# A change to a kernel

A Trainium2 kernel in raw Bass. Each change is traced through the code before it is run; then its result is given, and at the end why.

## The inputs

From the reference program:

~~~python
kernel_name = 'mk_prb_d1_jaxref_r4_178328'
_drawn_inputs = setup_inputs
def setup_inputs(seed: int=0):
    np.random.seed(seed)
    _w = jnp.asarray
    def _L0_attn_setup():
        import jax, jax.numpy as jnp
        import numpy as np
        B, T, C = (64, 64, 256)
        N_HEAD, HEAD_SIZE, KV_RANK = (16, 64, 128)
        BLOCK_SIZE = 64
        key = jax.random.key(seed)
        ks = jax.random.split(key, 5)
        HD = N_HEAD * HEAD_SIZE
        def init(k, shape):
            fan_in = shape[0]
            bound = 1.0 / np.sqrt(fan_in)
            return jax.random.uniform(k, shape, jnp.float32, -bound, bound)
        return {'x': jax.random.normal(ks[0], (B, T, C), jnp.float32), 'w_kv_down': init(ks[1], (C, KV_RANK)), 'w_kv_up': init(ks[2], (KV_RANK, 2 * HD)), 'w_q': init(ks[3], (C, HD)), 'w_out': init(ks[4], (HD, C))}
    _L0_attn_in = _L0_attn_setup()
    def _L0_ffn_setup():
        import jax, jax.numpy as jnp
        import numpy as np
        H = 256
        I = 128
        E = 8
        K = 2
        SI = I * 2
        B, S = (2, 256)
        def _mlp(x, gw, uw, dw):
            return jax.nn.silu(x @ gw.T) * (x @ uw.T) @ dw.T
        key = jax.random.key(seed)
        ks = jax.random.split(key, 9)
        s = 0.02
        return {'x': jax.random.normal(ks[0], (B, S, H), jnp.float32), 'gate_w': jax.random.normal(ks[1], (E, H), jnp.float32) * s, 'lb_bias': jnp.zeros((E,), jnp.float32), 'expert_gate_w': jax.random.normal(ks[2], (E, I, H), jnp.float32) * s, 'expert_up_w': jax.random.normal(ks[3], (E, I, H), jnp.float32) * s, 'expert_down_w': jax.random.normal(ks[4], (E, H, I), jnp.float32) * s, 'shared_gate_w': jax.random.normal(ks[5], (SI, H), jnp.float32) * s, 'shared_up_w': jax.random.normal(ks[6], (SI, H), jnp.float32) * s, 'shared_down_w': jax.random.normal(ks[7], (H, SI), jnp.float32) * s}
    _L0_ffn_in = _L0_ffn_setup()
    _d = {'L0_attn_x': _L0_attn_in['x'], 'L0_attn_w_kv_down': _L0_attn_in['w_kv_down'], 'L0_attn_w_kv_up': _L0_attn_in['w_kv_up'], 'L0_attn_w_q': _L0_attn_in['w_q'], 'L0_attn_w_out': _L0_attn_in['w_out'], 'L0_ffn_gate_w': _L0_ffn_in['gate_w'], 'L0_ffn_lb_bias': _L0_ffn_in['lb_bias'], 'L0_ffn_expert_gate_w': _L0_ffn_in['expert_gate_w'], 'L0_ffn_expert_up_w': _L0_ffn_in['expert_up_w'], 'L0_ffn_expert_down_w': _L0_ffn_in['expert_down_w'], 'L0_ffn_shared_gate_w': _L0_ffn_in['shared_gate_w'], 'L0_ffn_shared_up_w': _L0_ffn_in['shared_up_w'], 'L0_ffn_shared_down_w': _L0_ffn_in['shared_down_w']}
    _x0 = _d['L0_attn_x']
    _d['L0_attn_x'] = jax.random.normal(jax.random.fold_in(jax.random.key(seed), 1), (8, 512, 256), dtype=_x0.dtype)
    del _x0
    return _d
def setup_inputs(seed=0):
    import zlib
    import numpy as np
    out = dict(_drawn_inputs(seed))
    spreads = {'L0_ffn_lb_bias': (0.0, 0.8)}
    factors = {'L0_attn_w_q': 32.606,
     'L0_ffn_gate_w': 7.838,
     'L0_ffn_expert_gate_w': 6.781,
     'L0_ffn_expert_up_w': 6.696,
     'L0_ffn_expert_down_w': 6.707,
     'L0_ffn_shared_gate_w': 3.38,
     'L0_ffn_shared_up_w': 3.345,
     'L0_ffn_shared_down_w': 3.349,
     'L0_attn_w_kv_down': 4.183,
     'L0_attn_w_kv_up': 3.732,
     'L0_attn_w_out': 3.748}
    for name, (base, spread) in spreads.items():
        noise = np.random.default_rng([zlib.crc32(name.encode()), seed]).standard_normal(out[name].shape)
        drawn = base * np.exp(spread * noise) if base else spread * noise
        out[name] = jnp.asarray(drawn.astype(out[name].dtype))
    for name, factor in factors.items():
        out[name] = (out[name] * factor).astype(out[name].dtype)
    return out
~~~

## The kernel

This version passes the check below. Parts that the changes do not touch are left out, as marked.

~~~python
from contextlib import ExitStack
import concourse.bass as bass
from concourse import mybir
F32 = mybir.dt.float32
F32R = mybir.dt.float32r
BF16 = mybir.dt.bfloat16
U32 = mybir.dt.uint32
ALU = mybir.AluOpType
ACT = mybir.ActivationFunctionType
AX = mybir.AxisListType
NBATCH = 8
T = 512
C = 256
NH = 16
NE = 8
NW = NE + 2
EPS = 1e-5
MB = 512
NBLK = 23
TOKENS = NBATCH * T
NHT = NBATCH * NH
PT_AT = [0, 512, 1152, 1024]
PT_Z = 896
PT_W = 1408
P_AT = [0, 128, 384, 768]
SPLIT_ORDER = [NE, NE + 1] + list(range(NE))
ROUTE_SUMS = 23
ROUTE_GAP = 12
ROUTE_OPS = 60
class Waits:
    def __init__(self, engine):
        self.engine = engine
        self.made = {}
    def wait_ge(self, sem, value):
        if value > self.made.get(id(sem), 0):
            self.made[id(sem)] = value
            self.engine.wait_ge(sem, value)
def work_order():
    ticks = [[]]
    def put(*piece):
        ticks[-1].append(piece)
    def tick(n=1):
        for _ in range(n):
            ticks.append([])
    jobs, timed_jobs, items, groups = {}, {}, [], []
    def at_time(start, *piece):
        timed_jobs.setdefault(int(start // 1), []).append((start % 1, piece))
    def at(s, *piece):
        jobs.setdefault(s, []).append(piece)
    for i in range(NW):
# ... lines 51 to 53 left out
    for b in range(NBATCH):
        s = 16 * b
        if b:
            at(s - 5 if b > 1 else s - 4, "xs_load", b)
        at_time(s - 3 if b else s - 4, "latent", b)
        at(s + 4, "acc_load", b)
    at(-4, "split_w", "k")
    at(-3, "split_w", "v")
    for P in range(NHT // 2):
        at_time(2 * P - 3 + (-0.2 if P else -1), "query", P)
        at_time(2 * P - 3 + (0.2 if P else 0), "key", P)
    for Gr in range(NHT // 4):
        at(4 * Gr - 2, "value", Gr, 0)
        at(4 * Gr - 1, "value", Gr, 1)
    def norm_jobs(b):
        at(b, "norm_rows", b, 0)
        at(b, "norm_rows", b, 1)
        at(b, "gate_columns", b - 1)
# ... lines 72 to 86 left out
    plan.sort(key=lambda x: x[0])
# ... lines 88 to 138 left out
    for s in range(min(list(jobs) + list(timed_jobs)), last + 1):
        steps = []
        if s >= NHT - 1:
            tick(8)
        if -1 <= s < NHT - 1:
            steps += [("scores", s + 1, j) for j in range(3)]
        if 1 <= s <= NHT:
            steps.append(("attend", s - 1))
        if 0 <= s < NHT:
# ... lines 148 to 154 left out
        fill.sort(key=lambda x: x[0])
        for i, piece in enumerate(steps):
# ... lines 157 to 178 left out
def attention_moe_kernel(nc, x, w_q, w_kvd, w_kvu, w_out, gate_w, lb_bias, w_moe, consts, out):
    ctx = ExitStack()
    with ctx:
        def sb(name, shape, dt=F32):
            return ctx.enter_context(nc.sbuf_tensor(name, shape, dt))
        def new_sem(name):
            return ctx.enter_context(nc.semaphore("s_" + name))
# ... lines 186 to 197 left out
        xg = sb("xg", [128, 2, 2, 512], F32R)
        lat = sb("lat", [128, 2, 512], F32R)
        vv = sb("vv", [128, 2, 4, 4, 128], F32R)
        qk = sb("qk", [128, 2, 2, 512], F32R)
        stk = sb("stk", [128, 2, 2, 3, 512], F32R)
        pp = sb("pp", [128, 2, 1280])
        ptH = sb("ptH", [128, PT_W], F32R)
        ptL = sb("ptL", [128, PT_W], F32R)
        rb = sb("rb", [128, 512])
# ... lines 207 to 210 left out
        hf = sb("hf", [128, 2, 512])
        hh = sb("hh", [128, 3, 2, 512], F32R)
        ident = sb("ident", [128, 128])
        identb = sb("identb", [128, 128], BF16)
        maskb = sb("maskb", [128, 256], BF16)
        gw = sb("gw", [128, 2, 8])
        gwH = sb("gwH", [128, 2, 8], F32R)
        gwL = sb("gwL", [128, 2, 8], F32R)
# ... lines 219 to 222 left out
        ve = sb("ve", [128, 4])
        half = sb("half", [128, 4])
        rstd = sb("rstd", [128, 4])
        nmax = sb("nmax", [128, 2, 4])
        rs = sb("rs", [128, 4, 8])
        rr = sb("rr", [128, 4, 8])
        rx = sb("rx", [128, 512])
# ... lines 230 to 236 left out
        PS = [ctx.enter_context(nc.psum_tensor(f"PS{i}", [128, 512], F32)) for i in range(8)]
        xs_d = nc.dram_tensor("xs_scratch", [NBATCH, 128, 2048], F32)
        wm_d = nc.dram_tensor("wm_scratch", [NW * 128, 1536], F32)
        xn_d = nc.dram_tensor("xn_scratch", [TOKENS, C], F32)
        id_d = nc.dram_tensor("id_scratch", [NBLK * MB, 1], F32)
        y_d = nc.dram_tensor("y_scratch", [NBLK * MB, C], F32)
        part_d = nc.dram_tensor("part_scratch", [TOKENS, C], F32)
        d_xin = [new_sem(f"d_xin{i}") for i in range(2)]
        d_ident, d_mask, d_gw, d_lb, d_kc, d_idz = (new_sem("d_" + n) for n in ("ident", "mask", "gw", "lb", "kc", "idz"))
# ... lines 246 to 250 left out
        d_tri, d_ids, d_idl = new_sem("d_tri"), new_sem("d_ids"), new_sem("d_idl")
        d_wmraw = new_sem("d_wmraw")
        d_wmd = [new_sem(f"d_wmd{i}") for i in range(2)]
        d_stk = [[new_sem(f"d_stk{i}{h}") for h in range(2)] for i in range(2)]
        d_acc = [new_sem(f"d_acc{i}") for i in range(2)]
        d_ring_s = [new_sem(f"d_ring_s{i}") for i in range(3)]
        d_ring_r = [new_sem(f"d_ring_r{i}") for i in range(3)]
# ... lines 258 to 263 left out
        p_S, p_T, p_rb, p_PV, p_out, p_bt, p_gu, p_dn = (
            new_sem("p_" + n) for n in ("S", "T", "rb", "PV", "out", "bt", "gu", "dn"))
        a_whi, a_xth, a_lgr, a_sig, a_lat, a_q, a_k, a_v, a_exp, a_pt, a_rb, a_yb, a_yh, a_wo = (
            new_sem("a_" + n) for n in ("whi", "xth", "lgr", "sig", "lat", "q", "k", "v", "exp", "pt", "rb", "yb", "yh",
                                        "wo"))
        a_wm, a_bt, a_tanh, a_hh, a_ys = (new_sem("a_" + n) for n in ("wm", "bt", "tanh", "hh", "ys"))
        v_cst, v_wlo, v_st, v_mv, v_xn, v_xtl, v_lg, v_ro, v_tot, v_tokens, v_lat, v_q, v_k, v_v = (
            new_sem("v_" + n) for n in ("cst", "wlo", "st", "mv", "xn", "xtl", "lg", "ro", "tot", "tokens", "lat", "q",
                                        "k", "v"))
        v_max, v_pt, v_rr, v_rx, v_ya, v_wo, v_wm, v_bt, v_sg, v_h, v_add, v_fx = (
            new_sem("v_" + n) for n in ("max", "pt", "rr", "rx", "ya", "wo", "wm", "bt", "sg", "h", "add", "fx"))
# ... lines 275 to 277 left out
        def walk():
            for i in range(len(ticks)):
                for lag in range(12, -1, -1):
                    if i >= lag:
                        for piece in ticks[i - lag]:
                            yield (lag, piece[0]) + tuple(piece[1:]) + (0,) * (3 - len(piece))
# ... lines 284 to 291 left out
        whi_at = {n: i + 1 for i, n in enumerate(("d", "q0", "q1", "k", "v"))}
# ... lines 293 to 298 left out
        def last_add(b):
            return max(fixed[b, 0], fixed[b, 1])
        def split_done(i):
            q = SPLIT_ORDER.index(i)
            return d_wmd[q % 2], 16 * (q // 2 + 1)
        def down_done(k):
            return 2 * group_of[k] + 2
        released_by = {
            "scores": lambda n, j: (a_exp, 4 * n + (2, 3, 4)[j]),
            "transposes": lambda n, j: (v_pt, 3 * n + j + 1),
            "norm_rows": lambda b, c: (v_xtl, 2 * b + c + 1),
            "gate_logits": lambda b, _: (a_lgr, b + 1),
# ... lines 311 to 325 left out
        takers = []
        for t in ticks:
            for piece in t:
                if piece[0] == "totals":
                    takers += [("totals", 0, 0), ("totals", 1, 0)]
                elif piece[0] in released_by:
                    takers.append((tuple(piece) + (0, 0))[:3])
        place = {piece: i for i, piece in enumerate(takers)}
        def bank(*piece):
            return PS[place[piece] % 8]
        def released(*piece):
            i = place[piece]
            if i < 8:
                return g_cst, 1
            before = takers[i - 8]
            return released_by[before[0]](*before[1:])
# ... lines 342 to 359 left out
        ROUTE = ["s", "w", "c0", "c1", "A", "tot", "pos", "tri"]
        yr = xg[:, :, :, :].rearrange("p a c n -> p (a c n)").bitcast(F32)
        def rv(name, n=256):
            i = 1024 + 256 * ROUTE.index(name)
            return acc_flat[:, i:i + n]
        def rv3(name):
            return rv(name).rearrange("p (t e) -> p t e", e=8)
        def wr_flat(i):
            return wr_all[:, 2048 * i:2048 * i + 2048]
        def x_in(b):
            return acc[:, 1 + b % 2, :, :]
        def xT_part(b, c):
            if b < 1:
                return xs[:, 0, c, :], xs[:, 1, c, :]
            w = wr_flat(b % 2)
            return w[:, c * 512:c * 512 + 512], w[:, 1024 + c * 512:1536 + c * 512]
        def xs_ready(b):
            return (v_xtl, 2) if b < 1 else (d_xs, 16 * b)
        def out_w(c):
            s = slice(c * 1024, c * 1024 + 1024)
            return (w_out[:, s],) + tuple(a[:, :, :].rearrange("p c n -> p (c n)")[:, s] for a in (woH, woL))
        def rows128(d):
            return d.rearrange("(t p) c -> p t c", p=128)
        def tile2(g):
            return g[:, :].rearrange("p (t n) -> p t n", t=2)
        def S_tiles(j):
            return (0, 1) if j == 0 else (j + 1,)
        def f32(a):
            return a.bitcast(F32)
        def sync_program(e):
            w = Waits(e)
            e.dma_start(x_in(0), rows128(x[0])).then_inc(d_xin[0], 16)
            e.dma_start(ident[:, :], consts[:, 0:128]).then_inc(d_ident, 16)
            e.dma_start(hf[:, 0, 0:256], consts[:, 128:384]).then_inc(d_mask, 16)
            e.dma_start(gw[:, :, :], gate_w).then_inc(d_gw, 16)
            e.dma_start(lb[:, :], lb_bias).then_inc(d_lb, 16)
            e.dma_start(kc[:, :], consts[:, 384:520]).then_inc(d_kc, 16)
            for name in ("d", "q0", "q1", "k", "v"):
                if name == "q0":
# ... lines 399 to 404 left out
            def moe_load(q):
                if q:
                    w.wait_ge(v_wm, q)
                else:
                    w.wait_ge(v_wlo, whi_at["v"])
                e.dma_start(xr_w, w_moe[SPLIT_ORDER[q]]).then_inc(d_wmraw, 16)
            for lag, kind, i, j in walk():
# ... lines 412 to 428 left out
                elif kind == "routing" and lag == 0:
                    w.wait_ge(v_lg, NBATCH)
                    w.wait_ge(p_xt, 2 * NBATCH)
                    for b in (NBATCH - 2, NBATCH - 1):
                        w.wait_ge(d_xn[b % 2], 16 * (b // 2 + 1))
                    e.dma_start(rv("tri", 128), consts[:, 520:648]).then_inc(d_tri, 16)
                elif kind == "tokens_load" and lag == 0:
                    w.wait_ge(d_ids, 16 * 64)
# ... lines 437 to 444 left out
                    e.dma_start(wm_d[r:r + 128, :], f32(hh_all[:, 1536 * s:1536 * s + 1536])).then_inc(d_wmd[s], 16)
                    if i + 1 < NW:
                        moe_load(i + 1)
                elif kind == "key" and lag == 4:
                    w.wait_ge(a_q, i + 1)
                    w.wait_ge(v_q, i + 1)
                    w.wait_ge(a_k, i + 1)
                    w.wait_ge(v_k, i + 1)
                    if i >= 2:
                        w.wait_ge(p_S, 4 * (2 * (i - 2) + 1) + 4)
                    for h in range(2):
                        d = stk[:, i % 2, h, :, :]
                        s = slice(64 * h, 64 * h + 64)
                        e.dma_start(f32(d[0:64, 0:2, :]), f32(qk[s, 0, :, :])).then_inc(d_stk[i % 2][h], 16)
                        e.dma_start(f32(d[64:128, 0:2, :]), f32(qk[s, 1, :, :])).then_inc(d_stk[i % 2][h], 16)
                        e.dma_start(f32(d[0:64, 2, :]), f32(qk[s, 1, 1, :])).then_inc(d_stk[i % 2][h], 16)
                        e.dma_start(f32(d[64:128, 2, :]), f32(qk[s, 0, 1, :])).then_inc(d_stk[i % 2][h], 16)
                elif kind == "acc_load" and lag == 0:
                    if i >= 2:
                        w.wait_ge(d_store[i % 2], 16 * (i // 2))
# ... lines 465 to 502 left out
                elif kind == "w_out" and lag == 0:
                    if i:
                        w.wait_ge(v_wo, 1)
                    else:
                        w.wait_ge(v_wlo, whi_at["k"])
                    e.dma_start(acc[:, 0, :, :].rearrange("p t n -> p (t n)"), out_w(i)[0]).then_inc(d_wout, 16)
            w.wait_ge(d_fstore, 16 * 5)
            w.wait_ge(d_store[0], 16 * 4)
            w.wait_ge(d_store[1], 16 * 4)
        def tensor_program(e):
            w = Waits(e)
            def three(o, pairs, first=True, last=True):
                for i, (aH, aL, bH, bL) in enumerate(pairs):
                    e.matmul(o, aH, bH, start=first and i == 0, stop=False)
                    e.matmul(o, aH, bL, start=False, stop=False)
                    done = e.matmul(o, aL, bH, start=False, stop=last and i == len(pairs) - 1)
                return done
            for lag, kind, i, j in walk():
                if lag:
                    continue
                if kind in released_by and kind != "totals":
                    g = bank(kind, i, j)
                    free = released(kind, i, j)
                if kind == "scores":
                    P, h = divmod(i, 2)
                    d = stk[:, P % 2, h, :, :]
                    kk, q1, q2 = d[:, 0, :], d[:, 1, :], d[:, 2, :]
                    w.wait_ge(d_stk[P % 2][h], 64 * (P // 2 + 1))
                    w.wait_ge(v_cst, 4)
                    w.wait_ge(*free)
                    for t in S_tiles(j):
                        n = max(256, 128 * (t + 1))
                        at = 256 if t == 1 else 0
                        o = g[:, at:at + n]
                        q = slice(128 * t, 128 * t + 128)
                        m = (g[:, at:at + 256], maskb[:, :]) if t == 0 else (g[:, at + 128 * t:at + 128 * t + 128],
                                                                            maskb[:, 0:128])
                        e.matmul(o, q1[:, q], kk[:, 0:n], start=True, stop=False)
                        e.matmul(o, q2[:, q], kk[:, 0:n], start=False, stop=False)
                        e.matmul(m[0], identb[:, :], m[1], start=False, stop=True).then_inc(p_S, 1)
                elif kind == "transposes":
                    w.wait_ge(*free)
                    for kt, q0, at in ([(j, j, 0)] if j < 2 else [(3, 3, 0), (2, 2, 128)]):
                        for t in range(q0, 4):
                            w.wait_ge(a_exp, 4 * i + t + 1)
                            o = g[:, at + 128 * (t - q0):at + 128 * (t - q0) + 128]
                            done = e.transpose(o, pp[:, i % 2, P_AT[t] + 128 * kt:P_AT[t] + 128 * kt + 128], ident[:, :])
                    done.then_inc(p_T, 1)
                elif kind == "attend":
                    Gr = i // 4
                    w.wait_ge(v_v, 2 * Gr + 2)
                    w.wait_ge(v_pt, 3 * i + 1)
                    w.wait_ge(*free)
                    for kt in range(4):
                        w.wait_ge(v_pt, 3 * i + min(kt, 2) + 1)
                        q0, at, n = ((0, 0, 512), (128, 512, 384), (256, 1152, 256), (256, 896, 256))[kt]
                        for m in (ptH, ptL):
                            done = e.matmul(g[:, q0:q0 + n], vv[:, Gr % 2, kt, i % 4, :], m[:, at:at + n],
                                            start=kt == 0 and m is ptH, stop=kt == 3 and m is ptL)
                    done.then_inc(p_PV, 1)
                elif kind == "recip_rows":
                    w.wait_ge(v_rx, i + 1)
                    w.wait_ge(*free)
                    for t in range(4):
                        s = slice(128 * t, 128 * t + 128)
                        done = e.transpose(g[:, s], rx[:, s], ident[:, :])
                    done.then_inc(p_rb, 1)
                elif kind == "query":
                    b, p = divmod(i, 8)
                    s = slice(p * 128, p * 128 + 128)
                    w.wait_ge(*xs_ready(b))
                    w.wait_ge(v_wlo, whi_at["q1"])
                    w.wait_ge(*free)
                    three(g[:, :], [(wqH[:, c, s], wqL[:, c, s], xs[:, 0, c, :], xs[:, 1, c, :])
                                    for c in range(2)]).then_inc(p_q, 1)
                elif kind == "key":
                    b, p = divmod(i, 8)
                    s = slice(p * 128, p * 128 + 128)
                    w.wait_ge(v_lat, b + 1)
                    w.wait_ge(v_wlo, whi_at["k"])
                    w.wait_ge(*free)
                    three(g[:, :], [(wkH[:, s], wkL[:, s], lat[:, 0, :], lat[:, 1, :])]).then_inc(p_k, 1)
                elif kind == "value":
# ... lines 586 to 674 left out
        def scalar_program(e):
            w = Waits(e)
            def copy(o, i):
                return e.activation(o, i, ACT.Copy)
            for lag, kind, i, j in walk():
                if kind == "split_w" and lag == 0:
                    raw, _, oH, _ = raw_w[i]
                    w.wait_ge(d_wraw[i], 16)
                    copy(oH, raw).then_inc(a_whi, 1)
                elif kind == "w_out" and lag == 12:
                    w.wait_ge(d_wout, 16 * i + 16)
                    copy(out_w(i)[1], acc[:, 0, :, :].rearrange("p t n -> p (t n)")).then_inc(a_wo, 1)
                elif kind == "split_moe" and lag == 5:
                    s = i % 2
                    w.wait_ge(d_wmraw, 16 * i + 16)
                    if i >= 2:
                        w.wait_ge(d_wmd[s], 16 * (i // 2))
                    copy(hh_all[:, 1536 * s:1536 * s + 768], xr_w).then_inc(a_wm, 1)
                elif kind == "norm_rows" and lag == 0:
                    w.wait_ge(p_xt, 2 * i + j + 1)
                    if i >= 3:
                        w.wait_ge(d_xsd[i % 2], 16 * ((i - 2 + 1) // 2) if i % 2 else 16 * ((i - 2) // 2))
                        w.wait_ge(p_lgt, i - 1)
                    copy(xT_part(i, j)[0], bank(kind, i, j)[:, :]).then_inc(a_xth, 1)
                elif kind == "gate_logits" and lag == 0:
                    w.wait_ge(p_lgt, i + 1)
                    if i:
                        w.wait_ge(p_lgc, i)
                    copy(hf[0:8, 1, :], bank(kind, i, j)[0:8, :]).then_inc(a_lgr, 1)
                elif kind == "routing" and lag == 0:
                    w.wait_ge(v_lg, NBATCH)
                    w.wait_ge(p_xt, 2 * NBATCH)
                    for b in (NBATCH - 2, NBATCH - 1):
                        w.wait_ge(d_xn[b % 2], 16 * (b // 2 + 1))
                    e.activation(rv("s"), lgf, ACT.Exp, scale=-1.0).then_inc(a_sig, 1)
                elif kind == "latent" and lag == 0:
                    w.wait_ge(p_lat, i + 1)
                    if i:
                        w.wait_ge(p_k, 8 * i)
                        w.wait_ge(p_v, 8 * i)
                    copy(lat[:, 0, :], bank(kind, i, j)[:, :]).then_inc(a_lat, 1)
                elif kind == "query" and lag == 0:
                    w.wait_ge(p_q, i + 1)
                    if i:
                        w.wait_ge(d_stk[(i - 1) % 2][0], 64 * ((i - 1) // 2 + 1))
                        w.wait_ge(d_stk[(i - 1) % 2][1], 64 * ((i - 1) // 2 + 1))
                    copy(qk[:, 0, 1, :], bank(kind, i, j)[:, :]).then_inc(a_q, 1)
                elif kind == "key" and lag == 0:
                    w.wait_ge(p_k, i + 1)
                    if i:
                        w.wait_ge(d_stk[(i - 1) % 2][0], 64 * ((i - 1) // 2 + 1))
                        w.wait_ge(d_stk[(i - 1) % 2][1], 64 * ((i - 1) // 2 + 1))
                    e.activation(qk[:, 0, 0, :], bank(kind, i, j)[:, :], ACT.Copy, scale=0.125).then_inc(a_k, 1)
                elif kind == "value" and lag == 0:
                    w.wait_ge(p_v, 2 * i + j + 1)
                    if i >= 2:
                        w.wait_ge(p_PV, 4 * (i - 2) + 4)
                    copy(vv[:, i % 2, 2 * j:2 * j + 2, :, 0:64],
                         bank(kind, i, j)[:, :].rearrange("p (t h n) -> p t h n", t=2, h=4)).then_inc(a_v, 1)
                elif kind == "scores" and lag == 2:
                    P, h = divmod(i, 2)
                    g = bank(kind, i, j)
                    w.wait_ge(v_max, 3 * i + j + 1)
                    for t in S_tiles(j):
                        n = 128 * (t + 1)
                        at = 256 if t == 1 else 0
                        if i >= 2:
                            w.wait_ge(p_T, 3 * (i - 2) + min(t, 2) + 1)
                        else:
                            w.wait_ge(v_wlo, whi_at["q1"])
                        if i >= 8:
                            w.wait_ge(v_rr, P - 3)
                        e.activation(pp[:, i % 2, P_AT[t]:P_AT[t] + n], g[:, at:at + n], ACT.Exp,
                                     bias=nmax[:, i % 2, t:t + 1],
                                     accum_out=rs[:, P % 4, 2 * t + h:2 * t + h + 1]).then_inc(a_exp, 1)
                elif kind == "transposes" and lag == 0:
                    at, n = ((0, 512), (512, 384), (1024, 384))[j]
                    w.wait_ge(p_T, 3 * i + j + 1)
                    if i:
                        w.wait_ge(p_PV, i)
                    else:
                        w.wait_ge(g_cst, 4)
                    copy(ptH[:, at:at + n], bank(kind, i, j)[:, 0:n]).then_inc(a_pt, 1)
                elif kind == "recip_rows" and lag == 0:
                    w.wait_ge(p_rb, i + 1)
                    if i:
                        w.wait_ge(g_y, i)
                    copy(rb[:, :], bank(kind, i, j)[:, :]).then_inc(a_rb, 1)
                elif kind == "attend" and lag == 0:
                    P, h = divmod(i, 2)
                    w.wait_ge(p_PV, i + 1)
                    if P:
                        w.wait_ge(g_yl, P)
                    copy(yf[64 * h:64 * h + 64, :], bank(kind, i, j)[64:128, :]).then_inc(a_yb, 1)
                elif kind == "attend" and lag == 5 and i % 2:
                    P = i // 2
                    w.wait_ge(g_y, P + 1)
                    if P >= 2:
                        w.wait_ge(p_out, 2 * (P // 2))
                    copy(yy[:, P % 2, 0, :], yf[:, :]).then_inc(a_yh, 1)
                elif kind == "block_rows" and lag == 0:
                    w.wait_ge(p_bt, 2 * i + j + 1)
                    if i:
                        w.wait_ge(p_gu, 2 * routed_item[i - 1] + 2)
                    copy(xg[:, 0, j, :], bank(kind, i, j)[:, :]).then_inc(a_bt, 1)
                elif kind == "gate_up" and lag == 0 and j == 0:
                    w.wait_ge(p_gu, 2 * i + 1)
                    if i >= 2:
                        w.wait_ge(g_hl, i - 1)
                    else:
                        w.wait_ge(p_lgc, NBATCH)
                    e.activation(hf[:, i % 2, :], bank(kind, i, j)[:, :], ACT.Tanh, scale=0.5).then_inc(a_tanh, 1)
                elif kind == "gate_up" and lag == 4 and j == 1:
                    w.wait_ge(v_h, i + 1)
# ... lines 789 to 804 left out
            def own():
                if count[0]:
                    w.wait_ge(v_ro, count[0])
                count[0] += 1
            def tt(o, a, b, op):
                own()
                e.tensor_tensor(o, a, b, op).then_inc(v_ro, 1)
            def ts(o, a, s1, s2, op1, op2=None):
                own()
                if op2 is None:
                    e.tensor_scalar(o, a, s1, None, op1).then_inc(v_ro, 1)
                else:
                    e.tensor_scalar(o, a, s1, s2, op1, op2).then_inc(v_ro, 1)
            def reduce(o, a, op):
                own()
                e.tensor_reduce(o, a, AX.X, op).then_inc(v_ro, 1)
            def recip(o):
                own()
                e.reciprocal(o, o).then_inc(v_ro, 1)
            def cp(o, a):
                own()
                e.tensor_copy(o, a).then_inc(v_ro, 1)
            def bm(m):
                return m[:, :].unsqueeze(2).to_broadcast([128, 32, 8])
            def bt(m):
                return m.unsqueeze(1).to_broadcast([128, 32, 8])
# ... lines 831 to 937 left out
        def vector_program(e):
            w = Waits(e)
            route = route_ops(e, w)
            def low(o, a, hi):
                return e.tensor_tensor(o, a, f32(hi), ALU.subtract)
            w.wait_ge(d_gw, 16)
            e.tensor_copy(gwH[:, :, :], gw[:, :, :]).then_inc(v_cst, 1)
            w.wait_ge(v_cst, 1)
            low(gwL[:, :, :], gw[:, :, :], gwH[:, :, :]).then_inc(v_cst, 1)
            w.wait_ge(d_ident, 16)
            e.tensor_copy(identb[:, :], ident[:, :]).then_inc(v_cst, 1)
            w.wait_ge(d_mask, 16)
            e.tensor_copy(maskb[:, :], hf[:, 0, 0:256]).then_inc(v_cst, 1)
            for lag, kind, i, j in walk():
                if kind == "norm_stats" and lag == 0:
                    a = x_in(i)
# ... lines 954 to 964 left out
                elif kind == "norm_scale" and lag == 0:
                    a = x_in(i)
                    w.wait_ge(g_rstd, i + 1)
                    for t in range(4):
                        e.tensor_scalar(a[:, t, :], a[:, t, :], mv[:, t, 0:1], rstd[:, t:t + 1], ALU.subtract,
                                        ALU.mult).then_inc(v_xn, 1)
                elif kind == "split_w" and lag == 0:
                    raw, _, oH, oL = raw_w[i]
                    w.wait_ge(a_whi, whi_at[i])
                    low(oL, raw, oH).then_inc(v_wlo, 1)
                elif kind == "w_out" and lag == 12:
                    w.wait_ge(a_wo, i + 1)
                    low(out_w(i)[2], acc[:, 0, :, :].rearrange("p t n -> p (t n)"), out_w(i)[1]).then_inc(v_wo, 1)
                elif kind == "split_moe" and lag == 6:
                    s = i % 2
# ... lines 980 to 982 left out
                elif kind == "norm_rows" and lag == 1:
                    oH, oL = xT_part(i, j)
                    w.wait_ge(a_xth, 2 * i + j + 1)
                    low(oL, bank(kind, i, j)[:, :], oH).then_inc(v_xtl, 1)
                elif kind == "gate_columns" and lag == 0:
                    w.wait_ge(p_lgc, i + 1)
# ... lines 989 to 1007 left out
                elif kind == "latent" and lag == 1:
                    w.wait_ge(a_lat, i + 1)
                    low(lat[:, 1, :], bank(kind, i, j)[:, :], lat[:, 0, :]).then_inc(v_lat, 1)
                elif kind == "query" and lag == 3:
                    w.wait_ge(a_q, i + 1)
                    low(qk[:, 1, 1, :], bank(kind, i, j)[:, :], qk[:, 0, 1, :]).then_inc(v_q, 1)
                elif kind == "key" and lag == 3:
                    w.wait_ge(a_k, i + 1)
                    e.scalar_tensor_tensor(qk[:, 1, 0, :], bank(kind, i, j)[:, :], 0.125, f32(qk[:, 0, 0, :]), ALU.mult,
                                           ALU.subtract).then_inc(v_k, 1)
                elif kind == "value" and lag == 3:
                    w.wait_ge(a_v, 2 * i + j + 1)
                    low(vv[:, i % 2, 2 * j:2 * j + 2, :, 64:128],
                        bank(kind, i, j)[:, :].rearrange("p (t h n) -> p t h n", t=2, h=4),
                        vv[:, i % 2, 2 * j:2 * j + 2, :, 0:64]).then_inc(v_v, 1)
                elif kind == "scores" and lag == 0:
                    g = bank(kind, i, j)
                    if i >= 2:
                        w.wait_ge(a_exp, 4 * (i - 2) + S_tiles(j)[-1] + 1)
                    w.wait_ge(p_S, 4 * i + S_tiles(j)[-1] + 1)
                    if j == 0:
                        e.tensor_reduce(nmax[:, i % 2, 0:2], g[:, :].rearrange("p (t k) -> p t k", t=2), AX.X, ALU.max,
                                        negate=True).then_inc(v_max, 1)
                    else:
                        e.tensor_reduce(nmax[:, i % 2, j + 1:j + 2], g[:, 0:128 * (j + 2)], AX.X, ALU.max,
                                        negate=True).then_inc(v_max, 1)
                elif kind == "transposes" and lag == 2:
                    at, n = ((0, 512), (512, 384), (1024, 384))[j]
                    w.wait_ge(a_pt, 3 * i + j + 1)
                    low(ptL[:, at:at + n], bank(kind, i, j)[:, 0:n], ptH[:, at:at + n]).then_inc(v_pt, 1)
                elif kind == "recip" and lag == 0:
                    w.wait_ge(a_exp, 8 * i + 8)
                    if i >= 4:
                        w.wait_ge(v_rx, i - 3)
                    e.reciprocal(rr[:, i % 4, :], rs[:, i % 4, :]).then_inc(v_rr, 1)
                    w.wait_ge(v_rr, i + 1)
                    if i:
                        w.wait_ge(p_rb, i)
                    else:
                        w.wait_ge(v_wlo, whi_at["d"])
                    e.tensor_copy(rx[:, :].rearrange("p (a n) -> p a n", a=8),
                                  rr[:, i % 4, :].unsqueeze(2).to_broadcast([128, 8, 64])).then_inc(v_rx, 1)
# ... lines 1050 to 1067 left out
                elif kind == "block_rows" and lag == 2:
                    w.wait_ge(a_bt, 2 * i + j + 1)
                    low(xg[:, 1, j, :], bank(kind, i, j)[:, :], xg[:, 0, j, :]).then_inc(v_bt, 1)
                elif kind == "gate_up" and lag == 2 and j == 0:
                    t = hf[:, i % 2, :]
# ... lines 1073 to 1097 left out
        def gpsimd_program(e):
# ... lines 1099 to 1103 left out
            for lag, kind, i, j in walk():
# ... lines 1105 to 1161 left out
                elif kind == "attend" and lag == 3 and i % 2:
                    P = i // 2
# ... lines 1164 to 1166 left out
                elif kind == "attend" and lag == 6 and i % 2:
                    P = i // 2
# ... lines 1169 to 1173 left out
        def _(eng):
            sync_program(eng)
        @block.scalar
        def _(eng):
            scalar_program(eng)
        @block.vector
        def _(eng):
            vector_program(eng)
        @block.gpsimd
        def _(eng):
            gpsimd_program(eng)
        @block.tensor
        def _(eng):
            tensor_program(eng)
def kernel(**inputs):
# ... lines 1189 to 1192 left out
    def rows(w, n):
        return np.ascontiguousarray(w.reshape(n, 128, -1).transpose(1, 0, 2).reshape(128, -1))
# ... lines 1195 to 1201 left out
    consts = np.zeros((128, 648), np.float32)
# ... lines 1203 to 1211 left out
    arrays = {
# ... lines 1213 to 1218 left out
        "lb_bias": np.tile(a["L0_ffn_lb_bias"][None, :], (128, 1)),
# ... lines 1220 to 1224 left out
    args = [nc.dram_tensor(k, v.shape, mybir.dt.from_np(v.dtype), kind="ExternalInput").ap() for k, v in arrays.items()]
    args.append(nc.dram_tensor("out_0", (NBATCH, T, C), F32, kind="ExternalOutput").ap())
# ... lines 1227 to 1230 left out
~~~

## The check

Each version is built for the chip and then run in the instruction-level simulator with its race detector on. The run must end, and the outputs must be finite and agree with the reference within bounds. A version can fail by a data race, a semaphore race, a deadlock, NaN or inf, wrong values, a read of memory that it has not written, or a refusal by the build. The simulator fills memory that was never written with NaN and refuses most reads of bytes that still belong to an earlier tile.

## Change 1, to the kernel above

~~~diff
--- before.py
+++ after.py
@@ -140,8 +140,8 @@
         steps = []
         if s >= NHT - 1:
             tick(8)
-        if -1 <= s < NHT - 1:
-            steps += [("scores", s + 1, j) for j in range(3)]
+        if -2 <= s < NHT - 2:
+            steps += [("scores", s // 2 + 1, j) for j in ((2,) if s % 2 else (0, 1))]
         if 1 <= s <= NHT:
             steps.append(("attend", s - 1))
         if 0 <= s < NHT:
@@ -198,9 +198,8 @@
         xg = sb("xg", [128, 2, 2, 512], F32R)
         lat = sb("lat", [128, 2, 512], F32R)
         vv = sb("vv", [128, 2, 4, 4, 128], F32R)
-        qk = sb("qk", [128, 2, 2, 512], F32R)
-        stk = sb("stk", [128, 2, 2, 3, 512], F32R)
-        pp = sb("pp", [128, 2, 1280])
+        qk = sb("qk", [128, 2, 2, 2, 512], F32R)
+        pp = sb("pp", [128, 4, 1280])
         ptH = sb("ptH", [128, PT_W], F32R)
         ptL = sb("ptL", [128, PT_W], F32R)
         rb = sb("rb", [128, 512])
@@ -211,8 +210,8 @@
         hf = sb("hf", [128, 2, 512])
         hh = sb("hh", [128, 3, 2, 512], F32R)
         ident = sb("ident", [128, 128])
-        identb = sb("identb", [128, 128], BF16)
-        maskb = sb("maskb", [128, 256], BF16)
+        identb = sb("identb", [128, 2, 128], BF16)
+        maskb = sb("maskb", [128, 2, 256], BF16)
         gw = sb("gw", [128, 2, 8])
         gwH = sb("gwH", [128, 2, 8], F32R)
         gwL = sb("gwL", [128, 2, 8], F32R)
@@ -223,7 +222,7 @@
         ve = sb("ve", [128, 4])
         half = sb("half", [128, 4])
         rstd = sb("rstd", [128, 4])
-        nmax = sb("nmax", [128, 2, 4])
+        nmax = sb("nmax", [128, 4, 4])
         rs = sb("rs", [128, 4, 8])
         rr = sb("rr", [128, 4, 8])
         rx = sb("rx", [128, 512])
@@ -251,7 +250,6 @@
         d_tri, d_ids, d_idl = new_sem("d_tri"), new_sem("d_ids"), new_sem("d_idl")
         d_wmraw = new_sem("d_wmraw")
         d_wmd = [new_sem(f"d_wmd{i}") for i in range(2)]
-        d_stk = [[new_sem(f"d_stk{i}{h}") for h in range(2)] for i in range(2)]
         d_acc = [new_sem(f"d_acc{i}") for i in range(2)]
         d_ring_s = [new_sem(f"d_ring_s{i}") for i in range(3)]
         d_ring_r = [new_sem(f"d_ring_r{i}") for i in range(3)]
@@ -304,7 +302,7 @@
         def down_done(k):
             return 2 * group_of[k] + 2
         released_by = {
-            "scores": lambda n, j: (a_exp, 4 * n + (2, 3, 4)[j]),
+            "scores": lambda P, jh: (a_exp, 8 * P + (2, 4, 5, 6, 7, 8)[jh]),
             "transposes": lambda n, j: (v_pt, 3 * n + j + 1),
             "norm_rows": lambda b, c: (v_xtl, 2 * b + c + 1),
             "gate_logits": lambda b, _: (a_lgr, b + 1),
@@ -328,6 +326,8 @@
             for piece in t:
                 if piece[0] == "totals":
                     takers += [("totals", 0, 0), ("totals", 1, 0)]
+                elif piece[0] == "scores":
+                    takers += [("scores", piece[1], 2 * piece[2]), ("scores", piece[1], 2 * piece[2] + 1)]
                 elif piece[0] in released_by:
                     takers.append((tuple(piece) + (0, 0))[:3])
         place = {piece: i for i, piece in enumerate(takers)}
@@ -384,13 +384,18 @@
             return g[:, :].rearrange("p (t n) -> p t n", t=2)
         def S_tiles(j):
             return (0, 1) if j == 0 else (j + 1,)
+        def exps(n, t):
+            P, h = divmod(n, 2)
+            return 8 * P + (1 + 2 * h, 2 + 2 * h, 5 + h, 7 + h)[t]
         def f32(a):
             return a.bitcast(F32)
         def sync_program(e):
             w = Waits(e)
             e.dma_start(x_in(0), rows128(x[0])).then_inc(d_xin[0], 16)
             e.dma_start(ident[:, :], consts[:, 0:128]).then_inc(d_ident, 16)
-            e.dma_start(hf[:, 0, 0:256], consts[:, 128:384]).then_inc(d_mask, 16)
+            e.dma_start(hf[:, 0, 0:384], consts[:, 0:384]).then_inc(d_mask, 16)
+            e.dma_start(hf[0:64, 1, 0:384], consts[64:128, 0:384]).then_inc(d_mask, 16)
+            e.dma_start(hf[64:128, 1, 0:384], consts[0:64, 0:384]).then_inc(d_mask, 16)
             e.dma_start(gw[:, :, :], gate_w).then_inc(d_gw, 16)
             e.dma_start(lb[:, :], lb_bias).then_inc(d_lb, 16)
             e.dma_start(kc[:, :], consts[:, 384:520]).then_inc(d_kc, 16)
@@ -445,20 +450,6 @@
                     e.dma_start(wm_d[r:r + 128, :], f32(hh_all[:, 1536 * s:1536 * s + 1536])).then_inc(d_wmd[s], 16)
                     if i + 1 < NW:
                         moe_load(i + 1)
-                elif kind == "key" and lag == 4:
-                    w.wait_ge(a_q, i + 1)
-                    w.wait_ge(v_q, i + 1)
-                    w.wait_ge(a_k, i + 1)
-                    w.wait_ge(v_k, i + 1)
-                    if i >= 2:
-                        w.wait_ge(p_S, 4 * (2 * (i - 2) + 1) + 4)
-                    for h in range(2):
-                        d = stk[:, i % 2, h, :, :]
-                        s = slice(64 * h, 64 * h + 64)
-                        e.dma_start(f32(d[0:64, 0:2, :]), f32(qk[s, 0, :, :])).then_inc(d_stk[i % 2][h], 16)
-                        e.dma_start(f32(d[64:128, 0:2, :]), f32(qk[s, 1, :, :])).then_inc(d_stk[i % 2][h], 16)
-                        e.dma_start(f32(d[0:64, 2, :]), f32(qk[s, 1, 1, :])).then_inc(d_stk[i % 2][h], 16)
-                        e.dma_start(f32(d[64:128, 2, :]), f32(qk[s, 0, 1, :])).then_inc(d_stk[i % 2][h], 16)
                 elif kind == "acc_load" and lag == 0:
                     if i >= 2:
                         w.wait_ge(d_store[i % 2], 16 * (i // 2))
@@ -520,33 +511,41 @@
             for lag, kind, i, j in walk():
                 if lag:
                     continue
-                if kind in released_by and kind != "totals":
+                if kind in released_by and kind not in ("totals", "scores"):
                     g = bank(kind, i, j)
                     free = released(kind, i, j)
                 if kind == "scores":
-                    P, h = divmod(i, 2)
-                    d = stk[:, P % 2, h, :, :]
-                    kk, q1, q2 = d[:, 0, :], d[:, 1, :], d[:, 2, :]
-                    w.wait_ge(d_stk[P % 2][h], 64 * (P // 2 + 1))
+                    w.wait_ge(v_q, i + 1)
+                    w.wait_ge(v_k, i + 1)
                     w.wait_ge(v_cst, 4)
-                    w.wait_ge(*free)
+                    banks = [bank(kind, i, 2 * j + h) for h in range(2)]
+                    for h in range(2):
+                        w.wait_ge(*released(kind, i, 2 * j + h))
+                    kH, qH = qk[:, i % 2, 0, 0, :], qk[:, i % 2, 0, 1, :]
+                    kL, qL = qk[:, i % 2, 1, 0, :], qk[:, i % 2, 1, 1, :]
                     for t in S_tiles(j):
                         n = max(256, 128 * (t + 1))
                         at = 256 if t == 1 else 0
-                        o = g[:, at:at + n]
                         q = slice(128 * t, 128 * t + 128)
-                        m = (g[:, at:at + 256], maskb[:, :]) if t == 0 else (g[:, at + 128 * t:at + 128 * t + 128],
-                                                                            maskb[:, 0:128])
-                        e.matmul(o, q1[:, q], kk[:, 0:n], start=True, stop=False)
-                        e.matmul(o, q2[:, q], kk[:, 0:n], start=False, stop=False)
-                        e.matmul(m[0], identb[:, :], m[1], start=False, stop=True).then_inc(p_S, 1)
+                        for a, m, first in ((qH, kH, True), (qH, kL, False), (qL, kH, False)):
+                            for h in range(2):
+                                r = slice(64 * h, 64 * h + 64)
+                                e.matmul(banks[h][:, at:at + n], a[r, q], m[r, 0:n], start=first, stop=False)
+                        m0, mn = (at, 256) if t == 0 else (at + 128 * t, 128)
+                        for u in range(2):
+                            for h in range(2):
+                                r = slice(64 * h, 64 * h + 64)
+                                done = e.matmul(banks[h][:, m0:m0 + mn], identb[r, u, :], maskb[r, u, 0:mn], start=False,
+                                                stop=u == 1)
+                                if u == 1 and t == S_tiles(j)[-1]:
+                                    done.then_inc(p_S, 1)
                 elif kind == "transposes":
                     w.wait_ge(*free)
                     for kt, q0, at in ([(j, j, 0)] if j < 2 else [(3, 3, 0), (2, 2, 128)]):
                         for t in range(q0, 4):
-                            w.wait_ge(a_exp, 4 * i + t + 1)
+                            w.wait_ge(a_exp, exps(i, t))
                             o = g[:, at + 128 * (t - q0):at + 128 * (t - q0) + 128]
-                            done = e.transpose(o, pp[:, i % 2, P_AT[t] + 128 * kt:P_AT[t] + 128 * kt + 128], ident[:, :])
+                            done = e.transpose(o, pp[:, i % 4, P_AT[t] + 128 * kt:P_AT[t] + 128 * kt + 128], ident[:, :])
                     done.then_inc(p_T, 1)
                 elif kind == "attend":
                     Gr = i // 4
@@ -715,16 +714,14 @@
                     copy(lat[:, 0, :], bank(kind, i, j)[:, :]).then_inc(a_lat, 1)
                 elif kind == "query" and lag == 0:
                     w.wait_ge(p_q, i + 1)
-                    if i:
-                        w.wait_ge(d_stk[(i - 1) % 2][0], 64 * ((i - 1) // 2 + 1))
-                        w.wait_ge(d_stk[(i - 1) % 2][1], 64 * ((i - 1) // 2 + 1))
-                    copy(qk[:, 0, 1, :], bank(kind, i, j)[:, :]).then_inc(a_q, 1)
+                    if i >= 2:
+                        w.wait_ge(p_S, 6 * (i - 1))
+                    copy(qk[:, i % 2, 0, 1, :], bank(kind, i, j)[:, :]).then_inc(a_q, 1)
                 elif kind == "key" and lag == 0:
                     w.wait_ge(p_k, i + 1)
-                    if i:
-                        w.wait_ge(d_stk[(i - 1) % 2][0], 64 * ((i - 1) // 2 + 1))
-                        w.wait_ge(d_stk[(i - 1) % 2][1], 64 * ((i - 1) // 2 + 1))
-                    e.activation(qk[:, 0, 0, :], bank(kind, i, j)[:, :], ACT.Copy, scale=0.125).then_inc(a_k, 1)
+                    if i >= 2:
+                        w.wait_ge(p_S, 6 * (i - 1))
+                    e.activation(qk[:, i % 2, 0, 0, :], bank(kind, i, j)[:, :], ACT.Copy, scale=0.125).then_inc(a_k, 1)
                 elif kind == "value" and lag == 0:
                     w.wait_ge(p_v, 2 * i + j + 1)
                     if i >= 2:
@@ -732,21 +729,22 @@
                     copy(vv[:, i % 2, 2 * j:2 * j + 2, :, 0:64],
                          bank(kind, i, j)[:, :].rearrange("p (t h n) -> p t h n", t=2, h=4)).then_inc(a_v, 1)
                 elif kind == "scores" and lag == 2:
-                    P, h = divmod(i, 2)
-                    g = bank(kind, i, j)
-                    w.wait_ge(v_max, 3 * i + j + 1)
-                    for t in S_tiles(j):
-                        n = 128 * (t + 1)
-                        at = 256 if t == 1 else 0
-                        if i >= 2:
-                            w.wait_ge(p_T, 3 * (i - 2) + min(t, 2) + 1)
-                        else:
-                            w.wait_ge(v_wlo, whi_at["q1"])
-                        if i >= 8:
-                            w.wait_ge(v_rr, P - 3)
-                        e.activation(pp[:, i % 2, P_AT[t]:P_AT[t] + n], g[:, at:at + n], ACT.Exp,
-                                     bias=nmax[:, i % 2, t:t + 1],
-                                     accum_out=rs[:, P % 4, 2 * t + h:2 * t + h + 1]).then_inc(a_exp, 1)
+                    for h in range(2):
+                        g = bank(kind, i, 2 * j + h)
+                        w.wait_ge(v_max, 6 * i + 2 * j + h + 1)
+                        for t in S_tiles(j):
+                            n = 128 * (t + 1)
+                            at = 256 if t == 1 else 0
+                            b = 2 * (i % 2) + h
+                            if i >= 2:
+                                w.wait_ge(p_T, 3 * (2 * (i - 2) + h) + min(t, 2) + 1)
+                            else:
+                                w.wait_ge(v_wlo, whi_at["q1"])
+                            if i >= 4:
+                                w.wait_ge(v_rr, i - 3)
+                            e.activation(pp[:, b, P_AT[t]:P_AT[t] + n], g[:, at:at + n], ACT.Exp,
+                                         bias=nmax[:, b, t:t + 1],
+                                         accum_out=rs[:, i % 4, 2 * t + h:2 * t + h + 1]).then_inc(a_exp, 1)
                 elif kind == "transposes" and lag == 0:
                     at, n = ((0, 512), (512, 384), (1024, 384))[j]
                     w.wait_ge(p_T, 3 * i + j + 1)
@@ -944,10 +942,9 @@
             e.tensor_copy(gwH[:, :, :], gw[:, :, :]).then_inc(v_cst, 1)
             w.wait_ge(v_cst, 1)
             low(gwL[:, :, :], gw[:, :, :], gwH[:, :, :]).then_inc(v_cst, 1)
-            w.wait_ge(d_ident, 16)
-            e.tensor_copy(identb[:, :], ident[:, :]).then_inc(v_cst, 1)
-            w.wait_ge(d_mask, 16)
-            e.tensor_copy(maskb[:, :], hf[:, 0, 0:256]).then_inc(v_cst, 1)
+            w.wait_ge(d_mask, 48)
+            e.tensor_copy(identb[:, :, :], hf[:, :, 0:128]).then_inc(v_cst, 1)
+            e.tensor_copy(maskb[:, :, :], hf[:, :, 128:384]).then_inc(v_cst, 1)
             for lag, kind, i, j in walk():
                 if kind == "norm_stats" and lag == 0:
                     a = x_in(i)
@@ -1010,27 +1007,29 @@
                     low(lat[:, 1, :], bank(kind, i, j)[:, :], lat[:, 0, :]).then_inc(v_lat, 1)
                 elif kind == "query" and lag == 3:
                     w.wait_ge(a_q, i + 1)
-                    low(qk[:, 1, 1, :], bank(kind, i, j)[:, :], qk[:, 0, 1, :]).then_inc(v_q, 1)
+                    low(qk[:, i % 2, 1, 1, :], bank(kind, i, j)[:, :], qk[:, i % 2, 0, 1, :]).then_inc(v_q, 1)
                 elif kind == "key" and lag == 3:
                     w.wait_ge(a_k, i + 1)
-                    e.scalar_tensor_tensor(qk[:, 1, 0, :], bank(kind, i, j)[:, :], 0.125, f32(qk[:, 0, 0, :]), ALU.mult,
-                                           ALU.subtract).then_inc(v_k, 1)
+                    e.scalar_tensor_tensor(qk[:, i % 2, 1, 0, :], bank(kind, i, j)[:, :], 0.125, f32(qk[:, i % 2, 0, 0, :]),
+                                           ALU.mult, ALU.subtract).then_inc(v_k, 1)
                 elif kind == "value" and lag == 3:
                     w.wait_ge(a_v, 2 * i + j + 1)
                     low(vv[:, i % 2, 2 * j:2 * j + 2, :, 64:128],
                         bank(kind, i, j)[:, :].rearrange("p (t h n) -> p t h n", t=2, h=4),
                         vv[:, i % 2, 2 * j:2 * j + 2, :, 0:64]).then_inc(v_v, 1)
                 elif kind == "scores" and lag == 0:
-                    g = bank(kind, i, j)
-                    if i >= 2:
-                        w.wait_ge(a_exp, 4 * (i - 2) + S_tiles(j)[-1] + 1)
-                    w.wait_ge(p_S, 4 * i + S_tiles(j)[-1] + 1)
-                    if j == 0:
-                        e.tensor_reduce(nmax[:, i % 2, 0:2], g[:, :].rearrange("p (t k) -> p t k", t=2), AX.X, ALU.max,
-                                        negate=True).then_inc(v_max, 1)
-                    else:
-                        e.tensor_reduce(nmax[:, i % 2, j + 1:j + 2], g[:, 0:128 * (j + 2)], AX.X, ALU.max,
-                                        negate=True).then_inc(v_max, 1)
+                    for h in range(2):
+                        g = bank(kind, i, 2 * j + h)
+                        b = 2 * (i % 2) + h
+                        if i >= 2:
+                            w.wait_ge(a_exp, exps(2 * (i - 2) + h, S_tiles(j)[-1]))
+                        w.wait_ge(p_S, 6 * i + 2 * j + h + 1)
+                        if j == 0:
+                            e.tensor_reduce(nmax[:, b, 0:2], g[:, :].rearrange("p (t k) -> p t k", t=2), AX.X, ALU.max,
+                                            negate=True).then_inc(v_max, 1)
+                        else:
+                            e.tensor_reduce(nmax[:, b, j + 1:j + 2], g[:, 0:128 * (j + 2)], AX.X, ALU.max,
+                                            negate=True).then_inc(v_max, 1)
                 elif kind == "transposes" and lag == 2:
                     at, n = ((0, 512), (512, 384), (1024, 384))[j]
                     w.wait_ge(a_pt, 3 * i + j + 1)
~~~

### Trace

1. Hunks in order.
 - `work_order`: scores are issued per head pair, j 0 and 1 on even slots, j 2 on odd ones.
 - Buffers: `qk` gains a double-buffer axis, `stk` goes, `pp` and `nmax` go from 2 to 4 slots, `identb` and `maskb` gain an axis of 2.
 - Semaphores `d_stk` go; `released_by`, `takers` and `exps` are recounted, with two banks per scores piece.
 - Sync: three `d_mask` DMAs into `hf`; the `key` lag 4 stacking DMAs are removed.
 - Tensor: scores become K=64 row tiles into `banks[0]` and `banks[1]`; transposes use `exps` and `i % 4`.
 - Scalar: query and key wait on `p_S`; the exps loop over h.
 - Vector: new constant copies, indexed `qk`, and reductions per h.

2. Schedule. `s // 2 + 1` at s=-2 gives P=0, j 0 and 1; s=-1 gives P=0, j 2; s=0 gives P=1; s=125 gives P=63, j 2. All 64 pairs get j 0, 1, 2 once. Head 2P is transposed at slot 2P and its scores are issued at 2P-2 and 2P-1. Query P sits at floor(2P-3.2)=2P-4 and key P at 2P-3 (P=0: -4 and -3), both ahead of scores P.

3. Space. `qk` adds 8192 bytes, `pp` 10240, `identb` 256, `maskb` 512, `nmax` 32; `stk` frees 24576. The net is 5344 bytes fewer per partition.

4. Is `a_exp` counted right? Scalar order within a pair: j=0 gives h0 t0, t1 and h1 t0, t1 (1 to 4); j=1 gives t2 for h0, h1 (5, 6); j=2 gives 7, 8. `(1 + 2 * h, 2 + 2 * h, 5 + h, 7 + h)[t]` agrees, and so does `(2, 4, 5, 6, 7, 8)[jh]`. `recip` still waits for 8i+8, the whole pair.

5. `p_S`: the increment is made only at `u == 1 and t == S_tiles(j)[-1]`, once per h, so 2 per piece and 6 per pair. The vector wait `6 * i + 2 * j + h + 1` matches: for pair 1, j=2, h=1 it is 12. The increments are issued h0 then h1, and the Trainium skill's TensorE page says MATMULs complete in program order, so count 2j+1 means bank h0. `v_max` has the same count, incremented once per reduction.

6. `qk` reuse. Query and key i≥2 wait for `p_S` ≥ 6(i-1). For i=2 that is 6, all of pair 0, the last reader of slot 0; for i=63 it is 372, pairs 0 to 61. The vector's earlier read of the high half is ordered too: `scores` waits for `v_q` and `v_k` at i+1. The low half is written after `a_q` or `a_k`, which follow the same `p_S` wait. Does this wait close a cycle? Scores i-2 finish at slot 2i-5 and query i is at 2i-4, so no cycle here.

7. `pp` and `nmax`. Slot `2 * (i % 2) + h` equals head 2i+h modulo 4, which the transposes read as `i % 4`. Overwrites wait for `p_T` of head 2(i-2)+h, tile by tile; that head is transposed by slot 2i-3, before scores i at 2i-2. For i<2 all four slots keep `w.wait_ge(v_wlo, whi_at["q1"])`. `nmax` is rewritten after `exps(2 * (i - 2) + h, ...)`. `rs` slot i%4 waits for `v_rr` ≥ i-3, the reciprocal of pair i-4.

8. Arithmetic. The old stack gave qH·kH+qL·kL and then qL·kH+qH·kL. The new code gives qH·kH, qH·kL and qL·kH; the lost low-by-low term is second order in the rounding residue. Indices match the writers: high key [0,0], high query [0,1], low key [1,0], low query [1,1].

9. Mask. `hf[:, 0]` holds consts rows in place and `hf[:, 1]` holds the halves exchanged. Head 0 adds rows 0–63 (u=0) and 64–127 (u=1); head 1 adds the same two halves in the other order. The sum is the full identity times mask. Columns: t=0 covers 0:256, t=1 covers 384:512, t=2 256:384, t=3 384:512, as before. All 128 partitions of both `hf` halves are loaded over 384 columns, and `d_mask` 48 needs all three DMAs. Those bytes are written before being read.

10. Row tiles. The Trainium skill's PSUM page warns that different row tiles must not write one bank at once. Here h selects both the row half and the bank: `banks[h]` takes only rows `64*h`. Two open groups are in two banks, so one start cannot clear the other's bits. Within j=0, t=1's start clears bits only after t=0's group is finished in the same bank. Operands a and m both start at partition 0 or 64, and N is at most 512.

11. Banks. `takers` adds two entries per scores piece in tensor order, and both releases are awaited. Can a cycle form? Scores are freed by the scalar at lag 2 and vector-freed query, key and value at lag 3. From a first scores piece, the two scores ticks take 4 banks plus fills; a cycle would need the ninth taker inside those ticks. Query at .8 of an even slot is followed mostly by single-bank pieces. The fill placement lines of `work_order` are left out, so an exact count for every slot is not available; the printed pieces do not reach eight.

12. `hf[0:8, 1, :]` is written by scalar `gate_logits` 0, where row 1 now also holds constants. Could it overtake the vector copies? Its bank comes from a logits matmul whose waits are left out. The printed vector code puts both copies ahead of the walk, and `v_xtl`, produced within the walk, is what the split x rows carry. A logits matmul on those rows follows the copies, since VectorE is a strict FIFO.

13. The removed vector wait on `d_ident`: `identb` now reads `hf`, so its own need is gone. `ident` is still read by TensorE transposes. The printed transposes name no `d_ident` wait; the earlier x transposes and their waits are left out. No printed line shows a dependence on the removed wait, so this stays a residual risk rather than a finding.

14. Weighing. Counts, buffer reuse, arithmetic, mask halves and bank separation all agree. The riskiest new access is the two concurrent row tiles, closed by `banks[h]` paired with `r`; reuse of `qk` is closed by `w.wait_ge(p_S, 6 * (i - 1))`. Remaining doubt is a race on `ident` or `hf`, or a bank cycle through unseen scheduling lines. The forecast is a pass.

Verdict before the run: it passes the check (chance of passing: 72 in 100).

### Result

The version deadlocked.

~~~text
DeadlockException: Deadlock detected!
simulate(): machine quiescent with 16 timeline(s) still parked — deadlock:
  Core 0: DVE waits for PE, PE waits for DVE.
  Core 0: DVE is stuck at I-3779 (TensorReduce, kernel.py:1028): s_p_S (Sem150) is 6 and must be >= 7. PE I-8720 (Matmult, kernel.py:538) would add 1, but comes 19 instructions after I-8701, where PE is stuck; 377 more instructions would add to it.
  Core 0: PE is stuck at I-8701 (EventSemaphore, just before kernel.py:533): s_v_k (Sem189) is 1 and must be >= 2. DVE I-3805 (TensorScalarPtr, kernel.py:1013) would add 1, but comes 15 instructions after I-3779, where DVE is stuck; 62 more instructions would add to it.
  Core 0: ACT is stuck at I-414 (Activation, ker
~~~

## Trying a fix

PE, before scores of pair 1, needs `v_k` 2 and sees 1. DVE would supply it from key 1 at lag 3, but stands earlier at the reduction needing `p_S` 6*1+0+0+1 = 7. The ACT line is cut. Key 1 lies in slot -1 (floor of -0.8), scores 1 opens slot 0. In `walk`, the key's lag 3 precedes the reduction only if at least three ticks separate the two pieces. Slot -1 lost two of its three scores pieces to `("scores", s // 2 + 1, j)`, so likely too few ticks remain; slots from 1 on also hold attention steps. The repair must supply this distance. Empty ticks before slot 0 do so without reordering takers; moving key 1 would change bank assignments.

~~~diff
--- before.py
+++ after.py
@@ -139,5 +139,5 @@
     for s in range(min(list(jobs) + list(timed_jobs)), last + 1):
         steps = []
-        if s >= NHT - 1:
+        if s == 0 or s >= NHT - 1:
             tick(8)
         if -2 <= s < NHT - 2:
~~~

Eight empty ticks put key 1's lag 3 work ahead of the first scores of pair 1 on DVE, so `v_k` reaches 2 before the reduction that needs `p_S` 7. Taker order, banks and counts are unchanged. The remaining risks are a later slot whose left-out fill lines leave a key or bank too close, and the dropped `d_ident` wait or reused `hf`, which the deadlock may have hidden. A pass is more likely than not. Chance of passing: 72 in 100.

The patched version passed the check.

The run confirms that the cycle at pair 1 is gone and that neither the dropped `d_ident` wait nor the reuse of `hf` fails the check; the patched version was not run on a chip. It adds more order than needed: by the order in `walk`, three ticks would suffice for this pair, and `tick(8)` puts work lagged by up to eight ticks from the earlier slots before slot 0's own pieces in every engine's order. Why slot -1 was short rests on left-out lines.

## Why change 1 failed

An engine meets its waits in program order, so a piece that supplies a wait must not stand behind one that depends on the waiter. The rule comes from the code and the message; the Trainium skill's pages give MATMULs in program order and VectorE a strict FIFO, so a chip would hang likewise (not run). Before the change, pair P's first scores stood at slot 2P-1, two slots after key P's at 2P-3; the change put them at 2P-2, one slot after.

The trace in hindsight. Step 2 stopped short: "both ahead of scores P" is true of the slots in which pieces are issued, but it does not show that their results are ready. What scores need is `v_k`, which DVE raises only at `kind == "key" and lag == 3`, while DVE's own reduction for scores stands at lag 0. Step 11 named "vector-freed query, key and value at lag 3" but used it only for counting banks. Step 6 cited the `v_q` and `v_k` waits as ordering and tested the cycle of `p_S` against `qk` reuse alone. Step 14's forecast of a pass was false: its remaining doubts left this cycle out.

Setting key 1 at slot -1 beside scores (1, 0) at slot 0, with a single step printed for slot -1, would have shown a margin likely under three ticks. The exact tick count is not printed, so before the run this was a strong suspicion and not a computed cycle. Step 11's "do not reach eight" was also asserted without a count; the patched version passes, but no count for every slot follows from that. Steps 3, 4, 5 and 9 hold.

To carry over. When a lagged software pipeline issues a consumer earlier, check for each engine that the lagged piece raising the awaited semaphore comes, in that engine's own order, before the piece that waits, directly or through another engine, on the consumer, especially in the short first slots.
